# Patch embedding, attention, and a routed eight-expert feed-forward with normalization

A Trainium2 kernel in raw Bass, and a series of changes to it. Each change is traced through the code, then its result is given.

Each engine has its own instruction block, and named semaphores are the only thing that orders one engine against another. `run_windows` pipelines the 32 images: patches are embedded, attention runs through PSUM tensors such as `p_misc`, `p_st` and `p_u`, and the pool engine scatters each normalized row into the DRAM tensor `slots` by expert. The expert stage works in 34 chunks of four 256-row units, loaded into buffers of `NBUF` = 3 slices, turned, sent through `up`, `rectify` and `down`, turned back, and given the residual and a normalization. Chunks 0 to 26 start inside the windows `b` = 6 to 32, and the rest run afterwards in `rounds`. `spread_out` writes a chunk to `out` as eight indirect DMAs from one of `NOUT` = 4 output slots.

## The inputs

The reference program's inputs, by name, type and shape:

~~~text
x: float32 [32, 1, 224, 224]
L0_tok_W: float32 [64, 49]
L0_tok_b: float32 [64]
L0_tok_pos: float32 [1, 1024, 64]
L0_attn_Wq: float32 [64, 64]
L0_attn_bq: float32 [64]
L0_attn_Wk: float32 [64, 64]
L0_attn_bk: float32 [64]
L0_attn_Wv: float32 [64, 64]
L0_attn_bv: float32 [64]
L0_attn_Wo: float32 [64, 64]
L0_attn_bo: float32 [64]
L0_ffn_gate_w: float32 [64, 8]
L0_ffn_gate_b: float32 [8]
L0_ffn_w1: float32 [8, 64, 256]
L0_ffn_b1: float32 [8, 256]
L0_ffn_w2: float32 [8, 256, 64]
L0_ffn_b2: float32 [8, 64]
~~~

## The kernel

This version passes the check below. Parts that the changes do not touch are left out, as marked.

~~~python
from contextlib import ExitStack
import numpy as np
import concourse.bass as bass
from concourse import mybir
F32 = mybir.dt.float32
F32R = mybir.dt.float32r
BF16 = mybir.dt.bfloat16
U32 = mybir.dt.uint32
ALU = mybir.AluOpType
ACT = mybir.ActivationFunctionType
AX = mybir.AxisListType
NB = 32
S = 1024
D = 64
PATCH = 49
P = 128
NT = S // P
T = NB * S
E = 8
FF = 256
CAP = -(-5 * T // (4 * E))
EPS = 1e-5
FAR = float(1 << 20)
FMAX = 3.4028235e38
ROW = D + 2
KTOK = D + 1 + PATCH
KA = D + 1
CG = D + E
GH = CG + 2
GP = D - 1 + GH
GT = CG + 1
HALF = 512
HB = FF // P
W1C = FF + 1
W2C = HB * D + HB
UNIT = 256
UT = UNIT // P
PAIRS = 2
CT = PAIRS * UT
REGION = T + UNIT
DUMMY = E * REGION
SLOTS = DUMMY + UNIT
BIG = float(1 << 19)
PACK = 1 << 19
NC = (NB * S // UNIT + E) // 4
HOST = [*range(6, NB + 1)]
INSIDE = len(HOST)
# ... lines 48 to 54 left out
IMAGE = [image_of(c) for c in range(NC)]
TABLES = sorted(set(IMAGE))
TAKEN = [4 * IMAGE.count(n) for n in TABLES]
STARTS = [sum(TAKEN[:i]) for i in range(len(TABLES))]
UNITS = sum(TAKEN)
LEFT = max(TAKEN)
LAST = IMAGE.index(NB - 1)
NBUF = 3
NOUT = 4
WIDE = (P, P, 1, E, E, NT, E, E * E, LEFT, E, E + 1)
DEEP = (KTOK, D, D, D, E, 1, KA)
def build(nc, x, posT, wqk, wide, deep, w1, w2, out):
    slots = nc.dram_tensor("slots", (SLOTS, ROW), F32, kind="Internal").ap()
    with ExitStack() as ctx:
        def sb(name, shape, dt=F32):
            return ctx.enter_context(nc.sbuf_tensor(name, shape, dt))
        def ps(name, shape):
            return ctx.enter_context(nc.psum_tensor(name, shape, F32))
        def sem(name):
            return ctx.enter_context(nc.semaphore(name))
# ... lines 75 to 159 left out
        t_x = sb("t_x", [P, E])
        t_up = sb("t_up", [P, E], U32)
        t_s = sb("t_s", [P, E + 1])
        t_ex = sb("t_ex", [P, LEFT])
        t_rc = sb("t_rc", [P, LEFT])
        tab = sb("tab", [P, UNITS], U32)
        b_w1 = sb("b_w1", [P, NBUF, PAIRS, W1C])
        b_w2 = sb("b_w2", [P, NBUF, PAIRS, 2, W2C])
        b_in = sb("b_in", [P, NBUF, 2, CT, ROW])
        b_x = sb("b_x", [P, CT, 2 * D])
        b_xT = sb("b_xT", [P, PAIRS, UNIT])
        b_h = sb("b_h", [P, HB, 2, PAIRS, UNIT])
        b_yT = sb("b_yT", [P, PAIRS, UNIT])
        b_eps = sb("b_eps", [P, 1])
        b_p = sb("b_p", [P, NT, D])
        b_fin = sb("b_fin", [P, NT, D], mybir.dt.uint8)
        b_pos = sb("b_pos", [P, NT, D])
        b_neg = sb("b_neg", [P, NT, D])
        b_n = sb("b_n", [P, NT, D])
# ... lines 179 to 192 left out
        def flat(t):
            return t[:, :, :].rearrange("p a b -> p (a b)")
        def tiles(t, w):
            return t[:, :, 0:4 * w].rearrange("p a (t c) -> p a t c", c=w)
        def four(ap):
            return ap.rearrange("p (a t) c -> p a t c", a=2)
        def per_token(ap, n):
            return ap.unsqueeze(2).broadcast_to([P, NT, n])
        def per_column_e(ap, n):
            return ap.unsqueeze(1).broadcast_to([P, n, E])
        def per_column(ap, n):
            return ap.unsqueeze(1).broadcast_to([P, NT, n])
        def unit_rows(at):
            return slots[bass.ds(at, UNIT), :].rearrange("(p j) w -> p j w", j=UT)
        out_rows = out.rearrange("b s d -> (b s) d")
        turned = tiles(p_misc, GT)
        p_pos = p_sm[:, 1, 0:NT * E].rearrange("p (j e) -> p j e", e=E)
        p_cnt = p_sm[:, 1, NT * E:NT * E + E]
        def banks(c):
            if c < INSIDE:
                return p_misc[:, 0, :], (p_misc, p_misc), p_misc[:, 0, :]
            return p_st[:, 0, :], (p_misc, p_u), p_sm[:, 0, :]
        def back_place(c):
            return p_misc[:, 1, :] if c < INSIDE and HOST[c] < NB else p_st[:, 1, :]
        def turned_back(c):
            return back_place(c).rearrange("p (j u d) -> p u j d", j=CT, d=D)
# ... lines 219 to 252 left out
        vs_ready = sem("vs_ready")
        rstd_ready = sem("rstd_ready")
        gap_ready = sem("gap_ready")
        ex_ready = sem("ex_ready")
        oh_ready = sem("oh_ready")
        pos_done = sem("pos_done")
        pos_read = sem("pos_read")
        prob_ready = sem("prob_ready")
        c_loaded = [sem(f"c_loaded{i}") for i in range(NBUF)]
        b_x_ready = sem("b_x_ready")
        b_t_done = sem("b_t_done")
        b_xT_ready = sem("b_xT_ready")
        b_h_done = sem("b_h_done")
        b_relu = sem("b_relu")
        b_y_done = sem("b_y_done")
        b_yT_ready = sem("b_yT_ready")
        b_back_done = sem("b_back_done")
        b_p_ready = sem("b_p_ready")
        b_clip_ready = sem("b_clip_ready")
        b_n_ready = sem("b_n_ready")
        b_num_ready = sem("b_num_ready")
        b_u_ready = sem("b_u_ready")
        b_mu_ready = sem("b_mu_ready")
        b_mm_ready = sem("b_mm_ready")
        b_c_ready = sem("b_c_ready")
        b_sq_ready = sem("b_sq_ready")
        b_vs_ready = sem("b_vs_ready")
        b_sd_ready = sem("b_sd_ready")
        b_rs_ready = sem("b_rs_ready")
        b_o_ready = sem("b_o_ready")
        b_scattered = [sem(f"b_scattered{i}") for i in range(NOUT)]
        set_link = sem("set_link")
        pool_step = sem("pool_step")
        POOL_SET = 2
        GS = 13
        NW = 5
        def of_parity(n, p, per):
            return (per // 2) * n + per - (per // 2) * p
        def run_windows(step, rounds):
            for b in range(-2, NB + 2):
                step(b, b % 6, lambda k: (b + k) // 3, lambda k: 0 <= b + k < NB)
            order = [chunk_of(NB - 1), chunk_of(NB), *range(INSIDE, LAST), None, None, *range(LAST, NC), None, None]
            rounds(zip(order[2:], order[1:], order))
        def chunk_of(b):
            return HOST.index(b) if b in HOST else None
        def max_place(n, j):
            return p_st if isinstance(n, int) and n == 0 and j % 2 else p_sm
        def after(eng, s, value):
            if not isinstance(value, int) or value > 0:
                eng.wait_ge(s, value)
# ... lines 303 to 310 left out
        def _(sp):
            for dst, src in ((c_deep[:, :], deep), (w_qk[:, :], wqk), (c_wide[:, :], wide),
                             (xt[0:D, 0, :], posT), (xt[0:D, 1, :], posT)):
                sp.dma_start(dst, src).then_inc(w_loaded, 16)
            for p in range(2):
                sp.dma_start(xt[KA:KTOK, p, :], x[p, :, :]).then_inc(x_loaded[p], 16)
            sp.dma_start(xr[KA:KTOK, :], x[1, :, :]).then_inc(raw_loaded, 16)
            def store_free_rows():
                sp.wait_ge(pool_set, POOL_SET)
                for e in range(E + 1):
                    sp.dma_start(unit_rows(e * REGION), free[:, :, :]).then_inc(free_stored, 16)
            def load_patches(n, p):
                sp.wait_ge(v_done, 2 * n - 2)
                sp.wait_ge(w_loaded, 16 * NW)
                sp.dma_start(xt[KA:KTOK, p, :], x[n, :, :]).then_inc(x_loaded[p], 16)
            def load_chunk(c):
                r = c % NBUF
                sp.wait_ge(table_ready, TABLES.index(IMAGE[c]) + 1)
                at, e = [], []
                for u in range(2 * PAIRS):
                    named = sp.value_load(tab[0:1, 2 * PAIRS * c + u:2 * PAIRS * c + u + 1], min_val=0,
                                          max_val=PACK * (E - 1) + DUMMY)
                    at.append((named & (PACK - 1)).with_bounds(min_val=0, max_val=DUMMY))
                    e.append((named >> 19).with_bounds(min_val=0, max_val=E - 1))
                if c == 0:
                    sp.wait_ge(free_stored, 16 * (E + 1))
                for p in range(2):
                    sp.wait_ge(scattered[p], 16 * NT * ((IMAGE[c] + 2 - p) // 2))
                if c >= NBUF:
                    sp.wait_ge(b_u_ready, c - NBUF + 1)
                    sp.wait_ge(b_yT_ready, c - NBUF + 1)
                for k in range(2 * PAIRS):
                    v, u = k // 2, k % 2
                    t = slice(v * UT, (v + 1) * UT)
                    sp.dma_start(b_in[:, r, u, t, :], unit_rows(at[k])).then_inc(c_loaded[r], 16)
                    sp.dma_start(b_w1[u * D:(u + 1) * D, r, v, :],
                                 w1[bass.ds(e[k], 1), :, :].rearrange("a k f -> (a k) f")).then_inc(c_loaded[r], 16)
                    sp.dma_start(b_w2[:, r, v, u, :], w2[bass.ds(e[k], 1), :, :].rearrange("a k f -> (a k) f"))\
                        .then_inc(c_loaded[r], 16)
            def step(b, c, third, has):
                par, tri = c % 2, (c + 2) % 3
                if b == 2:
                    store_free_rows()
                if has(2):
                    made, used = sp.lower_val(b + 3), sp.lower_val(NT * b)
                    sp.wait_ge(hi_ready, made)
                    sp.wait_ge(lo_ready, made)
                    if has(-1):
                        sp.wait_ge(st_done, used)
                    for dst, src in ((mQ[tri][0:D, :], hi[par][0:D, :]), (mQ[tri][D:P, :], hi[par][0:D, :]),
                                     (sK[tri][0:D, :], hi[par][D:P, :]), (sK[tri][D:P, :], lo[par][D:P, :])):
                        sp.dma_start(dst.bitcast(F32), src.bitcast(F32)).then_inc(spread_qk[tri], 16)
                if has(4):
                    sp.wait_ge(xl_ready, b + 4)
                    sp.wait_ge(w_loaded, 16 * NW)
                    sp.dma_start(xr[KA:KTOK, :], x[b + 4, :, :]).then_inc(raw_loaded, 16)
                if chunk_of(b + 1) is not None:
                    load_chunk(chunk_of(b + 1))
                if has(3) and has(0):
                    load_patches(b + 3, 1 - par)
                if has(2):
                    if has(0):
                        sp.wait_ge(st_done, NT * b + NT)
                    for dst, src in ((mR[par][0:D, :], lo[par][0:D, :]), (sR[par][0:D, :], hi[par][D:P, :])):
                        sp.dma_start(dst.bitcast(F32), src.bitcast(F32)).then_inc(spread_r[par], 16)
                if has(3) and has(1) and not has(0):
                    load_patches(b + 3, 1 - par)
            def rounds(alone):
                for c in range(INSIDE, NC):
                    load_chunk(c)
            run_windows(step, rounds)
            for r in range(NOUT):
                sp.wait_ge(b_scattered[r], 16 * NT * len(range(r, NC, NOUT)))
        @block.tensor
        def _(pe):
            pe.wait_ge(w_loaded, 16 * NW)
            pe.wait_ge(setup_v, 1)
            pe.matmul(p_misc[0:D, 0, 0:D], w_v[:, :], w_oTp[:, :], start=True, stop=True)
            pe.matmul(p_misc[0:D, 1, 0:E], c_centre[:, :], w_g[:, :], start=True, stop=True)
            pe.matmul(p_sm[0:D, 0, 0:1], w_oTp[:, :], w_bv[:, :], start=True, stop=True)\
                .then_inc(setup_p, 1)
            pe.wait_ge(setup_v, 2)
            pe.matmul(p_st[0:KA, 0, 0:CG], w_bl[:, :], w_cg[:, :], start=True, stop=True)
            pe.matmul(p_st[:, 1, 0:CG], w_lj[:, :], w_cg[:, :], start=True, stop=True)\
                .then_inc(setup_p, 1)
            pe.matmul(p_u[0:KTOK, 0, 0:2 * D], w_e[:, :], w_qk[:, :], start=True, stop=True)
# ... lines 397 to 400 left out
            def qk_product(n, p):
# ... lines 402 to 405 left out
                if chunk_of(n - 3) is not None:
                    pe.wait_ge(b_yT_ready, chunk_of(n - 3) + 1)
                for w, part in ((w_qkh, xh), (w_qkh, xl), (w_qkl, xh)):
                    for a in range(2):
                        last = pe.matmul(p_misc[:, a, :], w[:, :], part[0:KTOK, a * HALF:(a + 1) * HALF],
                                         start=(w is w_qkh and part is xh), stop=(w is w_qkl))
                last.then_inc(qk_done, 1)
            def project(n, p, r, qk_next):
                if r == 0:
                    pe.wait_ge(x_loaded[p], of_parity(n, p, 16))
                    if qk_next:
                        pe.wait_ge(lo_ready, n + 2)
                    after(pe, t_ready, n - 1)
                    if chunk_of(n - 1) is not None:
                        pe.wait_ge(b_xT_ready, chunk_of(n - 1) + 1)
                    if chunk_of(n - 2) is not None:
                        pe.wait_ge(b_p_ready, chunk_of(n - 2) + 1)
                else:
                    pe.wait_ge(v_ready, 2 * n + 1)
                    if chunk_of(n - 1) is not None:
                        pe.wait_ge(b_relu, HB * (chunk_of(n - 1) + 1))
                for j in range(4):
                    t = 4 * r + j
                    last = pe.matmul(p_misc[:, j // 2, (j % 2) * GP:(j % 2 + 1) * GP],
                                     xt[0:KTOK, p, t * P:(t + 1) * P], w_px[:, :], start=True, stop=True)
                last.then_inc(v_done, 1)
            def max_scores(n, t, nth, j):
                if j == 0:
                    pe.wait_ge(spread_qk[t], 64 * nth + 64)
                    after(pe, shift_ready, n)
                    after(pe, pos_read, n - 2)
                after(pe, max_done, j - 1 if isinstance(n, int) and n == 0 else NT * n + j)
                for a, keys in ((0, sK[t]), (1, hi[n % 2])):
                    h = slice(a * D, (a + 1) * D)
                    last = pe.matmul(max_place(n, j)[:, a, :], mQ[t][h, j * P:(j + 1) * P],
                                     keys[h, a * HALF:(a + 1) * HALF], start=True, stop=True)
                last.then_inc(sm_done, 1)
            def max_turn(n, p):
                wait_apart(pe, max_done, NT * n + NT)
                pe.transpose(p_sm[0:NT, 0, 0:P], mx[:, p, :], c_id[:, :]).then_inc(mt_done, 1)
            def scores(n, p, t, k):
                if k == 0:
# ... lines 448 to 453 left out
                for a in range(2):
                    last = pe.matmul(p_st[:, a, :], sR[p][0:D + NT, k * P:(k + 1) * P],
                                     mR[p][0:D + NT, a * HALF:(a + 1) * HALF], start=False, stop=True)
                last.then_inc(st_done, 1)
            def weighted_sum(n, p, r, halves=(0, 1)):
                if r == 0:
# ... lines 460 to 468 left out
                if 1 in halves:
                    last.then_inc(pv_done, 1)
            def turn_sums(n, qk_next):
                pe.wait_ge(u_ready, n + 1)
                if qk_next:
                    pe.wait_ge(lo_ready, n + 4)
                else:
                    after(pe, v_ready, 2 * min(n + 2, NB))
                    if chunk_of(n) is not None:
                        pe.wait_ge(b_yT_ready, chunk_of(n) + 1)
                for j in range(NT):
                    last = pe.matmul(p_misc[:, j // 4, (j % 4) * GT:(j % 4 + 1) * GT],
                                     uu[:, j * P:(j + 1) * P], w_j[:, :], start=True, stop=True)
                last.then_inc(turn_done, 1)
            def rows_turn(c):
                r = c % NBUF
                pe.wait_ge(c_loaded[r], 96 * PAIRS * (c // NBUF + 1))
                pe.wait_ge(b_x_ready, c + 1)
                if c < INSIDE:
                    pe.wait_ge(t_ready, min(HOST[c], NB))
                elif c == INSIDE:
                    pe.wait_ge(exp_done, NT * NB)
                else:
                    pe.wait_ge(b_xT_ready, c)
                for j in range(CT):
                    last = pe.transpose(banks(c)[0][:, j * P:(j + 1) * P], b_x[:, j, :], c_id[:, :])
                last.then_inc(b_t_done, 1)
            def turn_back(c):
                place = back_place(c)
                pe.wait_ge(b_yT_ready, c + 1)
                if c >= 1:
                    pe.wait_ge(b_p_ready, c)
                for j in range(CT):
                    last = pe.transpose(place[:, j * P:(j + 1) * P], b_yT[:, j // UT, j % UT * P:(j % UT + 1) * P], c_id[:, :])
                last.then_inc(b_back_done, 1)
            def up(c, f):
                r, place = c % NBUF, banks(c)[1][f]
                if f == 0:
                    pe.wait_ge(b_xT_ready, c + 1)
                    if c < INSIDE:
                        pe.wait_ge(v_ready, min(2 * (HOST[c] + 1) + 1, 2 * NB))
                        after(pe, b_p_ready, c)
                    elif c == INSIDE:
                        pe.wait_ge(t_ready, NB)
                if c < INSIDE and f == 1:
                    pe.wait_ge(b_relu, HB * c + 1)
                if c == INSIDE and f == 1:
                    pe.wait_ge(u_ready, NB)
                if c > INSIDE:
                    pe.wait_ge(b_relu, HB * (c - 1) + f + 1)
                for v in range(PAIRS):
                    for u in range(2):
                        h = slice(u * D, (u + 1) * D)
                        last = pe.matmul(place[:, u, v * UNIT:(v + 1) * UNIT], b_w1[h, r, v, f * P:(f + 1) * P],
                                         b_xT[h, v, :], start=True, stop=True)
                last.then_inc(b_h_done, 1)
            def down(c):
                r, place = c % NBUF, banks(c)[2]
                pe.wait_ge(b_relu, HB * (c + 1))
                if c < INSIDE:
                    pe.wait_ge(v_ready, min(2 * (HOST[c] + 1) + 2, 2 * NB))
                elif c == INSIDE:
                    pe.wait_ge(shift_ready, NB)
                if c >= 1:
                    pe.wait_ge(b_yT_ready, c)
                for v in range(PAIRS):
                    for f in range(HB):
                        for u in range(2):
                            last = pe.matmul(place[u * D:(u + 1) * D, v * UNIT:(v + 1) * UNIT],
                                             b_w2[:, r, v, u, f * D:(f + 1) * D], b_h[:, f, u, v, :],
                                             start=(f == 0), stop=(f == HB - 1))
                last.then_inc(b_y_done, 1)
            def positions(n):
                pe.wait_ge(oh_ready, n + 1)
                after(pe, tail_g, GS * n)
                pe.wait_ge(max_done, NT * min(n + 3, NB) if isinstance(n, int) else NT * n + 3 * NT)
                if n in TABLES:
                    pe.matmul(p_cnt, ones16[:, :], acc[:, :], start=True, stop=False)
# ... lines 547 to 554 left out
            def step(b, c, third, has):
                par = c % 2
                q = 1 - par
                if has(0):
                    max_turn(b, par)
                if has(-2):
                    positions(b - 2)
                if has(2):
                    qk_product(b + 2, par)
                for k in range(NT):
                    if has(0):
                        scores(b, par, c % 3, k)
                    if has(-1):
                        if k == 0:
                            weighted_sum(b - 1, q, 3)
                        if k == 1:
                            turn_sums(b - 1, has(2))
                    if k == 2 and has(0):
                        weighted_sum(b, par, 0, (0,))
                    m, back = chunk_of(b), chunk_of(b - 1)
                    if m is not None and k == 2:
                        rows_turn(m)
                    if back is not None and b <= NB and k == 2:
                        pe.wait_ge(t_ready, min(b, NB))
                        turn_back(back)
                    if m is not None and k in (4, 5):
                        up(m, k - 4)
                    if m is not None and k == 7:
                        down(m)
                    if has(1):
                        max_scores(b + 1, (c + 1) % 3, third(1), k)
                        if k in (3, 6):
                            project(b + 1, q, k // 6, has(2))
                    if has(0):
                        if k == 2:
                            weighted_sum(b, par, 0, (1,))
                        if k in (4, 5):
                            weighted_sum(b, par, 1, (k - 4,))
                        if k == 7:
                            weighted_sum(b, par, 2)
            def rounds(alone):
                for c, back, _ in alone:
                    if c is not None:
                        rows_turn(c)
                    if back is not None:
                        if back == INSIDE - 1:
                            pe.wait_ge(exp_done, NT * NB)
                        turn_back(back)
                    if c is not None:
                        up(c, 0)
                        up(c, 1)
                        down(c)
            run_windows(step, rounds)
        @block.scalar
        def _(act):
            act.wait_ge(const_set, 1)
            act.wait_ge(w_loaded, 16 * NW)
            act.wait_ge(x_loaded[0], 16)
            act.activation(xh[0:KTOK, :], xt[0:KTOK, 0, :], ACT.Copy).then_inc(xh_ready, 1)
            act.wait_ge(setup_v, 4)
            def qk_high(n, p, t, nth):
                act.wait_ge(qk_done, n + 1)
                if not isinstance(n, int) or n >= 2:
                    act.wait_ge(spread_qk[t], 64 * nth + 64)
                    act.wait_ge(spread_r[p], of_parity(n - 2, p, 32))
                    act.wait_ge(sm_done, NT * n - NT)
                act.activation(hi[p][:, :], flat(p_misc), ACT.Copy).then_inc(hi_ready, 1)
            def split_high(n):
                act.wait_ge(raw_loaded, 16 * n)
                act.wait_ge(qk_done, n)
                act.activation(xh[D:KTOK, :], xr[D:KTOK, :], ACT.Copy).then_inc(xh_ready, 1)
            def v_copy(n, p, r):
                act.wait_ge(v_done, 2 * n + r + 1)
# ... lines 628 to 634 left out
                act.activation(hh[:, p, t, :].rearrange("p (a t) c -> p a t c", a=2),
                               pv[:, :, :, D - 1:GP], ACT.Copy).then_inc(v_ready, 1)
            def exponent(n, k):
                act.wait_ge(st_done, NT * n + k + 1)
                after(act, pv_done, 4 * n + k // 2 - 1)
                act.activation(pT[k % 4][:, :], flat(p_st), ACT.Exp).then_inc(exp_done, 1)
            def u_copy(n):
                act.wait_ge(pv_done, 4 * n + 4)
                after(act, turn_done, n)
                act.activation(uu[:, :], flat(p_u), ACT.Copy).then_inc(u_ready, 1)
            def square(n):
                act.wait_ge(uc_ready, n + 1)
                after(act, vs_ready, n)
                act.activation(sq[:, :, :], uc[:, :, 0:D], ACT.Square).then_inc(sq_ready, 1)
            def gate_exp(n):
                act.wait_ge(gap_ready, n + 1)
                after(act, prob_ready, n)
                act.activation(ex[:, :, :], ld[:, :, :], ACT.Exp).then_inc(ex_ready, 1)
            def rows_beside(c):
                r = c % NBUF
                act.wait_ge(c_loaded[r], 96 * PAIRS * (c // NBUF + 1))
                if c >= 1:
                    act.wait_ge(b_t_done, c)
                act.activation(b_x[:, :, :].rearrange("p j (u d) -> p u j d", d=D), b_in[:, r, :, :, 0:D], ACT.Copy)\
                    .then_inc(b_x_ready, 1)
            def xT_copy(c):
                act.wait_ge(b_t_done, c + 1)
                if c >= 1:
                    act.wait_ge(b_h_done, HB * c)
                act.activation(b_xT[:, :, :].rearrange("p v r -> p (v r)"), banks(c)[0], ACT.Copy)\
                    .then_inc(b_xT_ready, 1)
            def rectify(c, f):
                r, place = c % NBUF, banks(c)[1][f]
                if c >= 1:
                    act.wait_ge(b_y_done, c)
                act.wait_ge(b_h_done, HB * c + f + 1)
                for u in range(2):
                    for v in range(PAIRS):
                        last = act.activation(b_h[:, f, u, v, :], place[:, u, v * UNIT:(v + 1) * UNIT], ACT.Relu,
                                              bias=b_w2[:, r, v, u, HB * D + f:HB * D + f + 1])
                last.then_inc(b_relu, 1)
            def sums_copy(c):
                r = c % NBUF
                act.wait_ge(b_y_done, c + 1)
                if c >= 1:
                    act.wait_ge(b_back_done, c)
                act.activation(b_yT[:, 0, :], banks(c)[2][:, 0:UNIT], ACT.Identity, bias=b_w1[:, r, 0, FF:W1C])
                act.activation(b_yT[:, 1, :], banks(c)[2][:, UNIT:2 * UNIT], ACT.Identity,
                               bias=b_w1[:, r, 1, FF:W1C]).then_inc(b_yT_ready, 1)
            def squares(c):
                act.wait_ge(b_c_ready, c + 1)
                if c >= 1:
                    act.wait_ge(b_vs_ready, c)
                act.activation(b_sq[:, :, :], b_c[:, :, :], ACT.Square).then_inc(b_sq_ready, 1)
            def deviation(c):
                act.wait_ge(b_vs_ready, c + 1)
                if c >= 1:
                    act.wait_ge(b_rs_ready, c)
                act.activation(b_sd[:, :], b_vs[:, :], ACT.Sqrt, bias=b_eps[:, 0:1], scale=1.0 / D)\
                    .then_inc(b_sd_ready, 1)
            def step(b, c, third, has):
                par = c % 2
                q = 1 - par
                m, back, done = chunk_of(b), chunk_of(b - 1), chunk_of(b - 2)
                if has(2):
                    qk_high(b + 2, par, c % 3, third(0))
                if m is not None:
                    rows_beside(m)
                for k in range(NT):
                    if k == 1 and has(-1):
                        u_copy(b - 1)
                    if k == 1 and has(3):
                        split_high(b + 3)
                    if done is not None and b <= NB and k == 2:
                        deviation(done)
                    if has(0):
                        exponent(b, k)
                    if m is not None and k == 2:
                        xT_copy(m)
                    if m is not None and k in (4, 5):
                        rectify(m, k - 4)
                    if k == 3 and has(-1):
                        square(b - 1)
                    if k == 7 and has(-1):
                        gate_exp(b - 1)
                    if k in (3, 6) and has(1):
                        v_copy(b + 1, q, k // 6)
                if m is not None:
                    sums_copy(m)
                if back is not None and b <= NB:
                    squares(back)
            def rounds(alone):
                for c, back, done in alone:
                    if done is not None:
                        deviation(done)
                    if c is not None:
                        rows_beside(c)
                        xT_copy(c)
                        rectify(c, 0)
                        rectify(c, 1)
                        sums_copy(c)
                    if back is not None:
                        squares(back)
            run_windows(step, rounds)
        @block.vector
        def _(dve):
            links = [1]
            def link(ins):
                links[0] += 1
                ins.then_inc(set_link, 1)
                dve.wait_ge(set_link, links[0])
# ... lines 746 to 814 left out
            TS = 3
            def attend(n, p):
                def step(i, ins):
                    ins.then_inc(tail_v, 1)
                    dve.wait_ge(tail_v, TS * n + i)
# ... lines 820 to 829 left out
            def sum_squares(n):
                dve.wait_ge(sq_ready, n + 1)
                after(dve, rstd_ready, n)
                dve.tensor_reduce(vs[:, :], sq[:, :, :], AX.X, ALU.add).then_inc(vs_ready, 1)
            def gate_step(n, i, ins):
                ins.then_inc(tail_g, 1)
                dve.wait_ge(tail_g, GS * n + i)
# ... lines 837 to 858 left out
            def probability(n, p):
                dve.wait_ge(ex_ready, n + 1)
                gate_step(n, 7, dve.tensor_reduce(se[:, :], ex[:, :, :], AX.X, ALU.add))
                dve.reciprocal(pr[:, :], se[:, :])
            steps = [0]
            def table(ins):
                steps[0] += 1
                ins.then_inc(table_step, 1)
                dve.wait_ge(table_step, steps[0])
            def count_rows():
                table(dve.tensor_tensor(t_cnt[:, :], p_cnt, c_base[:, :], ALU.add))
# ... lines 870 to 931 left out
            def finite(c):
                dve.wait_ge(b_p_ready, c + 1)
                dve.tensor_scalar(b_fin[:, :, :], b_p[:, :, :], 0.0, 0.0, ALU.mult, ALU.is_equal)
                dve.tensor_scalar(b_pos[:, :, :], b_p[:, :, :], 0.0, 1e4, ALU.max, ALU.min)
# ... lines 936 to 939 left out
                    .then_inc(b_clip_ready, 1)
                dve.wait_ge(b_clip_ready, c + 1)
                dve.tensor_tensor(b_n[:, :, :], b_pos[:, :, :], b_neg[:, :, :], ALU.add).then_inc(b_n_ready, 1)
                dve.wait_ge(b_n_ready, c + 1)
                dve.copy_predicated(b_n[:, :, :], b_fin[:, :, :], b_p[:, :, :]).then_inc(b_num_ready, 1)
            def residual_sum(c):
                r, o = c % NBUF, c % NOUT
                dve.wait_ge(b_num_ready, c + 1)
                if c >= NOUT:
                    dve.wait_ge(b_scattered[o], 16 * NT * (c // NOUT))
                dve.tensor_copy(b_ix[:, o, :].rearrange("p (u j) -> p u j", u=2), b_in[:, r, :, :, D + 1])
                dve.tensor_tensor(b_u[:, :, :].rearrange("p (u j) d -> p u j d", u=2),
                                  b_n[:, :, :].rearrange("p (u j) d -> p u j d", u=2), b_in[:, r, :, :, 0:D], ALU.add)\
                    .then_inc(b_u_ready, 1)
                dve.wait_ge(b_u_ready, c + 1)
                dve.tensor_reduce(b_mu[:, :], b_u[:, :, :], AX.X, ALU.add).then_inc(b_mu_ready, 1)
            def centre(c):
                dve.wait_ge(b_mu_ready, c + 1)
                dve.tensor_scalar(b_mm[:, :], b_mu[:, :], 1.0 / D, None, ALU.mult).then_inc(b_mm_ready, 1)
# ... lines 959 to 1033 left out
            def rounds(alone):
                for c, back, done in alone:
                    if done is not None:
                        sum_of_squares(done)
                    if back is not None:
                        weigh(back)
                        finite(back)
                    if done is not None:
                        scaled(done)
                    if back is not None:
                        to_numbers(back)
                        residual_sum(back)
                        centre(back)
            run_windows(step, rounds)
        @block.gpsimd
        def _(pool):
            pool.memset(free[:, :, :], 0.0).then_inc(pool_set, 1)
            pool.wait_ge(pool_set, 1)
            pool.memset(free[:, :, D + 1:ROW], FAR).then_inc(pool_set, 1)
            pool.wait_ge(w_loaded, 16 * NW)
            pool.wait_ge(const_set, 2)
            for p in range(2):
                pool.tensor_scalar(rows[:, p, :, D + 1], c_tok[:, :], float((p - 2) * S), None, ALU.add)\
                    .then_inc(pool_set, 1)
            pool.wait_ge(pool_set, 4)
            PS = 2
            def residual(n, p):
                wait_apart(pool, t_ready, n + 1)
                wait_apart(pool, v_ready, 2 * n + 2)
                wait_apart(pool, oh_ready, n)
                wait_apart(pool, sq_ready, n)
                pool.tensor_tensor(uc[:, :, :], tt[:, :, :], hh[:, p, :, 0:CG], ALU.add)\
                    .then_inc(uc_ready, 1)
            def counted(n, i, ins):
                ins.then_inc(pool_step, 1)
                wait_apart(pool, pool_step, PS * n + i)
            def norm_root(n):
                wait_apart(pool, vs_ready, n + 1)
                counted(n, 1, pool.tensor_scalar(ve[:, :], vs[:, :], 1.0 / D, EPS, ALU.mult, ALU.add))
                pool.tensor_tensor(rstd[:, :], ve[:, :], c_half[:, :], ALU.pow).then_inc(rstd_ready, 1)
            def norm_rows(n, p):
                pool.wait_ge(rstd_ready, n + 1)
                if n >= 2:
                    pool.wait_ge(scattered[p], of_parity(n - 2, p, 16 * NT))
                pool.tensor_tensor(rows[:, p, :, 0:D], uc[:, :, 0:D], per_token(rstd[:, :], D), ALU.mult)
                counted(n, 2, pool.tensor_scalar(rows[:, p, :, D + 1], rows[:, p, :, D + 1], float(2 * S), None,
                                                 ALU.add))
            def scatter(n, p, tiles):
                if 0 in tiles:
                    wait_apart(pool, prob_ready, n + 1)
                    wait_apart(pool, tail_g, GS * n + GS)
                    wait_apart(pool, pool_step, PS * n + 2)
                for j in tiles:
                    pool.indirect_dma_start(slots, bass.IndirectOffsetOnAxis(ap=idx[:, p, j:j + 1], axis=0),
                                            rows[:, p, j, :], None, bounds_check=SLOTS - 1,
                                            oob_is_err=False).then_inc(scattered[p], 16)
            def spread_out(c, tiles=range(NT)):
                o = c % NOUT
                pool.wait_ge(b_o_ready, c + 1)
                if c == LAST and 0 in tiles:
                    for i in range(NOUT):
                        pool.wait_ge(b_scattered[i], 16 * NT * len(range(i, LAST, NOUT)))
                for j in tiles:
                    pool.indirect_dma_start(out_rows, bass.IndirectOffsetOnAxis(ap=b_ix[:, o, j:j + 1], axis=0),
                                            b_o[:, o, j, :], None, bounds_check=T - 1,
                                            oob_is_err=False).then_inc(b_scattered[o], 16)
            def step(b, c, third, has):
                par = c % 2
                full = has(0)
                done = chunk_of(b - 2) if full else chunk_of(NB - 2) if b == NB + 1 else None
                if full and done is not None:
                    scatter(b - 2, par, range(4))
                    residual(b - 1, 1 - par)
                    scatter(b - 2, par, range(4, NT))
                    norm_root(b - 1)
                    spread_out(done, range(5))
                    norm_rows(b - 1, 1 - par)
                    spread_out(done, range(5, NT))
                    return
                if has(-2):
                    scatter(b - 2, par, range(6 if full else 4))
                if has(-1):
                    residual(b - 1, 1 - par)
                if has(-2):
                    scatter(b - 2, par, range(6, NT) if full else range(4, 6))
                if has(-1):
                    norm_root(b - 1)
                    norm_rows(b - 1, 1 - par)
                if has(-2) and not full:
                    scatter(b - 2, par, range(6, NT))
                if done is not None:
                    spread_out(done)
            def rounds(alone):
                for c, back, done in alone:
                    if done is not None:
                        spread_out(done)
            run_windows(step, rounds)
_INS = ["x", "posT", "wqk", "wide", "deep", "w1", "w2"]
def kernel(x, L0_tok_W, L0_tok_b, L0_tok_pos, L0_attn_Wq, L0_attn_bq, L0_attn_Wk, L0_attn_bk, L0_attn_Wv,
           L0_attn_bv, L0_attn_Wo, L0_attn_bo, L0_ffn_gate_w, L0_ffn_gate_b, L0_ffn_w1, L0_ffn_b1,
           L0_ffn_w2, L0_ffn_b2):
    import concourse.bacc as bacc
    from concourse.bass_utils import run_bass_kernel_spmd
    n = 32
    f = np.float32
    def columns(a):
        return a.reshape(*a.shape[:-1], P, NT).swapaxes(-1, -2).reshape(a.shape)
    patches = np.asarray(x).reshape(NB, n, 7, n, 7).transpose(0, 2, 4, 1, 3).reshape(NB, PATCH, S)
    wq, wk = np.asarray(L0_attn_Wq), np.asarray(L0_attn_Wk)
    up = np.concatenate([np.asarray(L0_ffn_w1), np.asarray(L0_ffn_b2)[:, :, None]], axis=2)
    down = np.asarray(L0_ffn_w2).reshape(E, HB, P, D).transpose(0, 2, 1, 3).reshape(E, P, HB * D)
    bias1 = np.asarray(L0_ffn_b1).reshape(E, HB, P).transpose(0, 2, 1)
    def all_rows(a):
        a = np.asarray(a, f).reshape(-1)
        return np.broadcast_to(a, (P, a.size))
    first = REGION * np.arange(E) + UNIT
    sumcol = np.zeros((P, 1), f)
    sumcol[[D - 1, P - 1]] = 1
    arrays = {
        "x": columns(patches),
        "posT": columns(np.asarray(L0_tok_pos)[0].T),
        "wqk": np.concatenate([np.concatenate([wq.T, wk.T], axis=1),
                               np.concatenate([np.asarray(L0_attn_bq), np.asarray(L0_attn_bk)])[None]]),
        "w1": up,
        "w2": np.concatenate([down, bias1], axis=2),
        "wide": np.concatenate([
            np.eye(P, dtype=f), np.triu(np.ones((P, P), f), 1), sumcol,
            np.broadcast_to(np.arange(E, 0, -1, dtype=f), (P, E)),
            all_rows(first - 1),
            np.arange(S, dtype=f).reshape(P, NT),
            np.broadcast_to(np.asarray(L0_ffn_gate_b), (P, E)),
            all_rows(np.tril(np.ones((E, E)))), all_rows(UNIT * np.arange(LEFT)),
            all_rows(first), all_rows([*first, BIG])], axis=1),
        "deep": np.concatenate([
            np.eye(D, dtype=f), np.asarray(L0_tok_b)[:, None], np.asarray(L0_tok_W),
            np.eye(D, dtype=f) - f(1 / D), np.asarray(L0_attn_Wv), np.asarray(L0_attn_Wo).T,
            np.asarray(L0_ffn_gate_w), np.asarray(L0_attn_bv)[:, None],
            np.eye(D, dtype=f), np.asarray(L0_attn_bo)[:, None]], axis=1),
    }
    nc = bacc.Bacc("TRN2", target_bir_lowering=False, num_devices=1)
    args, given = [], {}
    for name in _INS:
        a = np.ascontiguousarray(arrays[name])
        given[f"in_{name}"] = a
        args.append(nc.dram_tensor(f"in_{name}", a.shape, mybir.dt.from_np(a.dtype), kind="ExternalInput").ap())
    out = nc.dram_tensor("out_0", (NB, S, D), F32, kind="ExternalOutput").ap()
    build(nc, *args, out)
    r = run_bass_kernel_spmd(nc, [given], core_ids=[0])
    return r.results[0]["out_0"]
~~~

## The check

Each version is built for the chip and then run in the instruction-level simulator with its race detector on. The run must end, and the outputs must be finite and agree with the reference within bounds. A version can fail by a data race (a PSUM bank conflict among them), a semaphore race, a deadlock, NaN or inf, wrong values, a read of memory that it has not written, or a refusal by the build. The simulator fills memory that was never written with NaN and refuses most reads of bytes that still belong to an earlier tile.

## Change 1, to the kernel above

~~~diff
--- before.py
+++ after.py
@@ -423,7 +423,7 @@
                 else:
                     pe.wait_ge(v_ready, 2 * n + 1)
                     if chunk_of(n - 1) is not None:
-                        pe.wait_ge(b_relu, HB * (chunk_of(n - 1) + 1))
+                        pe.wait_ge(b_relu, 2 * PAIRS * HB * (chunk_of(n - 1) + 1))
                 for j in range(4):
                     t = 4 * r + j
                     last = pe.matmul(p_misc[:, j // 2, (j % 2) * GP:(j % 2 + 1) * GP],
@@ -511,20 +511,19 @@
                     elif c == INSIDE:
                         pe.wait_ge(t_ready, NB)
                 if c < INSIDE and f == 1:
-                    pe.wait_ge(b_relu, HB * c + 1)
+                    pe.wait_ge(b_relu, 2 * PAIRS * HB * c + 2 * PAIRS)
                 if c == INSIDE and f == 1:
                     pe.wait_ge(u_ready, NB)
                 if c > INSIDE:
-                    pe.wait_ge(b_relu, HB * (c - 1) + f + 1)
+                    pe.wait_ge(b_relu, 2 * PAIRS * HB * (c - 1) + 2 * PAIRS * (f + 1))
                 for v in range(PAIRS):
                     for u in range(2):
                         h = slice(u * D, (u + 1) * D)
-                        last = pe.matmul(place[:, u, v * UNIT:(v + 1) * UNIT], b_w1[h, r, v, f * P:(f + 1) * P],
-                                         b_xT[h, v, :], start=True, stop=True)
-                last.then_inc(b_h_done, 1)
+                        pe.matmul(place[:, u, v * UNIT:(v + 1) * UNIT], b_w1[h, r, v, f * P:(f + 1) * P],
+                                  b_xT[h, v, :], start=True, stop=True).then_inc(b_h_done, 1)
             def down(c):
                 r, place = c % NBUF, banks(c)[2]
-                pe.wait_ge(b_relu, HB * (c + 1))
+                pe.wait_ge(b_relu, 2 * PAIRS * HB * (c + 1))
                 if c < INSIDE:
                     pe.wait_ge(v_ready, min(2 * (HOST[c] + 1) + 2, 2 * NB))
                 elif c == INSIDE:
@@ -660,19 +659,18 @@
             def xT_copy(c):
                 act.wait_ge(b_t_done, c + 1)
                 if c >= 1:
-                    act.wait_ge(b_h_done, HB * c)
+                    act.wait_ge(b_h_done, 2 * PAIRS * HB * c)
                 act.activation(b_xT[:, :, :].rearrange("p v r -> p (v r)"), banks(c)[0], ACT.Copy)\
                     .then_inc(b_xT_ready, 1)
             def rectify(c, f):
                 r, place = c % NBUF, banks(c)[1][f]
                 if c >= 1:
                     act.wait_ge(b_y_done, c)
-                act.wait_ge(b_h_done, HB * c + f + 1)
                 for u in range(2):
+                    act.wait_ge(b_h_done, 2 * PAIRS * (HB * c + f) + 2 * (PAIRS - 1) + u + 1)
                     for v in range(PAIRS):
-                        last = act.activation(b_h[:, f, u, v, :], place[:, u, v * UNIT:(v + 1) * UNIT], ACT.Relu,
-                                              bias=b_w2[:, r, v, u, HB * D + f:HB * D + f + 1])
-                last.then_inc(b_relu, 1)
+                        act.activation(b_h[:, f, u, v, :], place[:, u, v * UNIT:(v + 1) * UNIT], ACT.Relu,
+                                       bias=b_w2[:, r, v, u, HB * D + f:HB * D + f + 1]).then_inc(b_relu, 1)
             def sums_copy(c):
                 r = c % NBUF
                 act.wait_ge(b_y_done, c + 1)
~~~

The change makes each matmul in up increment b_h_done and each activation in rectify increment b_relu, rescales the printed waits, and moves rectify's wait inside its loop over u. Two things are to be checked: whether rectify's b_h_done value for each u covers both matmuls writing place[:, u, :], and whether every b_relu threshold in project, up and down counts all the activations it must follow.

For each `(c, f)`, `up` issues matmuls with `(v, u)` = (0,0), (0,1), (1,0), (1,1), each adding 1 to `b_h_done`. The first and third write `place[:, 0, :]`; the second and fourth write `place[:, 1, :]`. `rectify` waits for `4 * (2c + f) + 3` at `u = 0` and one more at `u = 1`. The Trainium skill's TensorE page says matmuls finish in program order, so a count of 3 names the first three. Of the four, only the fourth can still run beside the `u = 0` reads, and it writes the other 512-column half, a different PSUM bank.

`rectify` makes four activations per call, so `b_relu` gains 8 per chunk. `project` and `down` wait for 8 times the chunk number plus 8, both calls of that chunk. Inside, `up` at `f == 1` waits for `8c + 4`, the four readers of the `p_misc` it overwrites. Past `INSIDE`, `8(c - 1) + 4(f + 1)` covers chunk `c - 1`'s readers of `p_misc`, then of `p_u`. `xT_copy`'s `8c` counts every earlier `up` matmul. Every threshold is reachable and ordered.

Verdict: it passes the check.

Result: the version passed the check.

## Change 2, to the kernel above

~~~diff
--- before.py
+++ after.py
@@ -280,7 +280,7 @@
         b_sd_ready = sem("b_sd_ready")
         b_rs_ready = sem("b_rs_ready")
         b_o_ready = sem("b_o_ready")
-        b_scattered = [sem(f"b_scattered{i}") for i in range(NOUT)]
+        b_scattered = [[sem(f"b_scattered{i}{h}") for h in range(2)] for i in range(NOUT)]
         set_link = sem("set_link")
         pool_step = sem("pool_step")
         POOL_SET = 2
@@ -380,7 +380,8 @@
                     load_chunk(c)
             run_windows(step, rounds)
             for r in range(NOUT):
-                sp.wait_ge(b_scattered[r], 16 * NT * len(range(r, NC, NOUT)))
+                for h in range(2):
+                    sp.wait_ge(b_scattered[r][h], 8 * NT * len(range(r, NC, NOUT)))
         @block.tensor
         def _(pe):
             pe.wait_ge(w_loaded, 16 * NW)
@@ -946,7 +947,8 @@
                 r, o = c % NBUF, c % NOUT
                 dve.wait_ge(b_num_ready, c + 1)
                 if c >= NOUT:
-                    dve.wait_ge(b_scattered[o], 16 * NT * (c // NOUT))
+                    for h in range(2):
+                        dve.wait_ge(b_scattered[o][h], 8 * NT * (c // NOUT))
                 dve.tensor_copy(b_ix[:, o, :].rearrange("p (u j) -> p u j", u=2), b_in[:, r, :, :, D + 1])
                 dve.tensor_tensor(b_u[:, :, :].rearrange("p (u j) d -> p u j d", u=2),
                                   b_n[:, :, :].rearrange("p (u j) d -> p u j d", u=2), b_in[:, r, :, :, 0:D], ALU.add)\
@@ -1087,16 +1089,19 @@
                     pool.indirect_dma_start(slots, bass.IndirectOffsetOnAxis(ap=idx[:, p, j:j + 1], axis=0),
                                             rows[:, p, j, :], None, bounds_check=SLOTS - 1,
                                             oob_is_err=False).then_inc(scattered[p], 16)
+            def landed(c, n):
+                pool.wait_ge(b_scattered[c % NOUT], 16 * (NT * (c // NOUT) + n))
             def spread_out(c, tiles=range(NT)):
                 o = c % NOUT
                 pool.wait_ge(b_o_ready, c + 1)
                 if c == LAST and 0 in tiles:
                     for i in range(NOUT):
-                        pool.wait_ge(b_scattered[i], 16 * NT * len(range(i, LAST, NOUT)))
+                        for h in range(2):
+                            pool.wait_ge(b_scattered[i][h], 8 * NT * len(range(i, LAST, NOUT)))
                 for j in tiles:
                     pool.indirect_dma_start(out_rows, bass.IndirectOffsetOnAxis(ap=b_ix[:, o, j:j + 1], axis=0),
                                             b_o[:, o, j, :], None, bounds_check=T - 1,
-                                            oob_is_err=False).then_inc(b_scattered[o], 16)
+                                            oob_is_err=False).then_inc(b_scattered[o][2 * j // NT], 16)
             def step(b, c, third, has):
                 par = c % 2
                 full = has(0)
@@ -1126,7 +1131,9 @@
             def rounds(alone):
                 for c, back, done in alone:
                     if done is not None:
-                        spread_out(done)
+                        for h in range(2):
+                            pool.wait_ge(b_scattered[(done - 1) % NOUT][h], 8 * NT * ((done - 1) // NOUT + 1))
+                            spread_out(done, range(h * NT // 2, (h + 1) * NT // 2))
             run_windows(step, rounds)
 _INS = ["x", "posT", "wqk", "wide", "deep", "w1", "w2"]
 def kernel(x, L0_tok_W, L0_tok_b, L0_tok_pos, L0_attn_Wq, L0_attn_bq, L0_attn_Wk, L0_attn_bk, L0_attn_Wv,
~~~

The change splits each b_scattered semaphore into two, one per half of a chunk's tiles, and makes rounds wait on the previous chunk's matching half before each half of spread_out. Two things are to be checked: whether every wait's multiple of 8 * NT equals what the scatters of that half add, and whether the scatters of chunk done - 1 are always issued before rounds waits for them.

`spread_out` increments `b_scattered[o][2 * j // NT]` with `NT` = 8, so tiles 0 to 3 feed half 0 and tiles 4 to 7 feed half 1. Four scatters of 16 add 64 = `8 * NT` per half and chunk, even where a window cuts the chunk at tile 5. `residual_sum` waits for 64 times `c // NOUT`, the earlier chunks in slot `o`; chunk `c` adds nothing until `b_o_ready`, which comes after that. The `LAST` wait and the final `sp` wait count `range(i, LAST, NOUT)` and `range(r, NC, NOUT)` by the same 64. Each is a full total, so no partial set of scatters can meet it.

In the windows, `done` reaches chunk 23 at `b` = 31, and `b` = 33 issues `chunk_of(30)` = 24. `rounds` then takes 25, 26 and upward through `NC - 1` in steps of one, the `None` entries skipped. Chunk `done - 1` is thus already on this same pool queue. The awaited `8 * NT * ((done - 1) // NOUT + 1)` is everything issued on that semaphore, so it is reached without ambiguity. `landed` is defined but never called.

Verdict: it passes the check.

Result: the version passed the check.

## Change 3, to the kernel above

~~~diff
--- before.py
+++ after.py
@@ -1087,6 +1087,8 @@
                     pool.indirect_dma_start(slots, bass.IndirectOffsetOnAxis(ap=idx[:, p, j:j + 1], axis=0),
                                             rows[:, p, j, :], None, bounds_check=SLOTS - 1,
                                             oob_is_err=False).then_inc(scattered[p], 16)
+            def landed(c, n):
+                pool.wait_ge(b_scattered[c % NOUT], 16 * (NT * (c // NOUT) + n))
             def spread_out(c, tiles=range(NT)):
                 o = c % NOUT
                 pool.wait_ge(b_o_ready, c + 1)
@@ -1126,7 +1128,14 @@
             def rounds(alone):
                 for c, back, done in alone:
                     if done is not None:
-                        spread_out(done)
+                        for j in range(0, NT, 2):
+                            if j > 4:
+                                landed(done, j - 4)
+                            elif j < 4:
+                                landed(done - 1, NT + j - 4)
+                            else:
+                                landed(done - 1, NT)
+                            spread_out(done, range(j, j + 2))
             run_windows(step, rounds)
 _INS = ["x", "posT", "wqk", "wide", "deep", "w1", "w2"]
 def kernel(x, L0_tok_W, L0_tok_b, L0_tok_pos, L0_attn_Wq, L0_attn_bq, L0_attn_Wk, L0_attn_bk, L0_attn_Wv,
~~~

The change adds a helper landed and makes rounds issue spread_out two tiles at a time, each pair behind a wait on b_scattered. Two things are to be checked: whether each value landed awaits identifies which scatters have completed, given the DMAs then in flight on that semaphore, and whether the scatters needed to reach that value are always issued before the wait.

In window `b` = 33, `spread_out(24)` issues eight indirect DMAs back to back, all incrementing `b_scattered[0]`. The six earlier chunks of that slot, 0 to 20, had already brought it to 16 × 48 = 768, because `residual_sum(24)` waited for that total. The first pass of `rounds` has `done` = 25 and `j` = 0, so it calls `landed(24, 4)`, which waits for 16 × (48 + 4) = 832 while the eight DMAs may raise it as far as 896.

The Trainium skill's DMA page says that nothing orders DMAs across the 16 engines, and each DMA raises the semaphore as its engines finish. The first four of the eight, or parts of all of them, can make 832. The value does not identify tiles 0 to 3, so the wait is a semaphore race.

Issue order is no obstacle: all eight scatters precede the wait on the pool queue, so 832 is reached. The pair that follows reads slot 1, and slot reuse is guarded by `residual_sum`'s full-count wait, so on a chip an early pass only advances the next scatters.

Verdict: it fails with a semaphore race.

Result: the version failed with a semaphore race.

~~~text
SemaphoreRace: Pool (I-18985) waits for semaphore $171 b_scattered0 >= 832, which can be met by Pool (I-18962) (incremented it to 784), Pool (I-18965) (incremented it to 800), Pool (I-18968) (incremented it to 816), Pool (I-18971) (incremented it to 832) and also by Pool (I-18974) (incremented it to 848), Pool (I-18977) (incremented it to 864), Pool (I-18980) (incremented it to 880), Pool (I-18983) (incremented it to 896): on hardware the wait may pass after either.
~~~
